# A change to a kernel

A Trainium2 kernel in raw Bass. Each change is traced through the code before it is run; then its result is given, and at the end why.

## The inputs

The reference program's inputs, by name, type and shape:

~~~text
x: float32 [1, 1024, 128]
ctx_1024: float32 [1, 6404, 128]
g_xattn: float32 [1]
g_ffn: float32 [1]
L0_xattn_Wq: float32 [128, 128]
L0_xattn_Wkv: float32 [16, 128]
L0_xattn_Wc: float32 [128, 128]
L0_ffn_rW1: float32 [128, 512]
L0_ffn_rb1: float32 [512]
L0_ffn_rW2: float32 [512, 512]
L0_ffn_rb2: float32 [512]
L0_ffn_rW3: float32 [512, 8]
L0_ffn_rb3: float32 [8]
L0_ffn_eW1: float32 [8, 128, 512]
L0_ffn_eb1: float32 [8, 512]
L0_ffn_eW2: float32 [8, 512, 128]
L0_ffn_eb2: float32 [8, 128]
~~~

## The kernel

This version passes the check below. Parts that the changes do not touch are left out, as marked.

~~~python
from contextlib import ExitStack
import concourse.bass as bass
from concourse import mybir
F32 = mybir.dt.float32
F32R = mybir.dt.float32r
BF16 = mybir.dt.bfloat16
U32 = mybir.dt.uint32
ALU = mybir.AluOpType
ACT = mybir.ActivationFunctionType
AX = mybir.AxisListType
P = 128
D = 128
TOK = 1024
NT = TOK // P
M = 6404
PAIRS = M // 2
NKV = -(-PAIRS // P)
TAIL = PAIRS - (NKV - 1) * P
H, DH = 16, 8
HALF = 512
NL = TOK // HALF
SCALE = 1.0 / (DH ** 0.5)
EPS = 1e-5
HID = 4 * D
KH = HID // P
E, TOPK = 8, 2
CAP = int(TOK / E * 1.25)
SLOTS = E * CAP
NS = SLOTS // P
NG, GH = 4, 4
RS = 32
W = 256
NQ = TOK // W
TQ = W // P
HB = HALF // W
NCH = 8
CH_ENDS = [2 * -(-PAIRS * (c + 1) // (2 * NCH)) for c in range(NCH)]
CHUNKS = [(0 if c == 0 else CH_ENDS[c - 1], CH_ENDS[c]) for c in range(NCH)]
CHUNK = max(e - b for b, e in CHUNKS)
MID = CHUNKS[NCH // 2][0]
NKG = -(-PAIRS // HALF)
LOWEST = -3.0e38
SEARCHED = NT - 2
STEP = CHUNKS[1][1] - CHUNKS[1][0]
LEAD = 5
FAR = 16384.0
def program(nc, x, ctx_mem, g_xattn, g_ffn, Wq, Wkv, Wc, rW1, rb1, rW2, rb2, rW3, rb3, eW1, eb1, eW2, eb2, out):
# ... lines 48 to 51 left out
    with ExitStack() as stack:
        def sb(name, shape, dt=F32):
            return stack.enter_context(nc.sbuf_tensor(name, shape, dt))
        def sem(name):
            return stack.enter_context(nc.semaphore(name))
        ps = stack.enter_context(nc.psum_tensor("ps", [P, 8 * HALF], F32))
        def bank(b, n=1):
            return ps[:, b * HALF:(b + n) * HALF]
        ident = sb("ident", [P, P])
# ... lines 61 to 64 left out
        C_WQ, C_WC, C_WKV, C_B, C_ROW = 0, 128, 256, 272, 320
# ... lines 66 to 85 left out
        def sba(name, shape, dt=F32):
            return attention.enter_context(nc.sbuf_tensor(name, shape, dt))
# ... lines 88 to 95 left out
        row10 = sba("row10", [1, E + 2])
        wk_rep = sba("wk_rep", [P, GH, RS])
        kd_blk = sba("kd_blk", [P, GH, HALF], F32R)
        q_rows = sba("q_rows", [P, NG, TOK], F32R)
        with ExitStack() as early:
            gain = early.enter_context(nc.sbuf_tensor("gain", [P, 3, CHUNK], F32))
            q_nat = early.enter_context(nc.sbuf_tensor("q_nat", [P, NT, D], F32))
            sel_hi = early.enter_context(nc.sbuf_tensor("sel_hi", [P, H, RS], F32R))
            sel_lo = early.enter_context(nc.sbuf_tensor("sel_lo", [P, H, RS], F32R))
            pick_p = early.enter_context(nc.sbuf_tensor("pick_p", [P, NT, P], BF16))
        k_blk = sba("k_blk", [P, GH, TOK], F32R)
        q_hi = sba("q_hi", [P, TOK], F32R)
        q_lo = sba("q_lo", [P, TOK], F32R)
# ... lines 109 to 123 left out
        diag = sba("diag", [P, P])
        id_row = sba("id_row", [P, TOK])
        own = sba("own", [P, P])
        not_earlier = sba("not_earlier", [P, P])
# ... lines 128 to 145 left out
        row_u = sba("row_u", [P, NT], U32)
        uses = sba("uses", [P, NT])
        weight_v = sba("weight_v", [P, NT])
        k_a = sba("k_a", [P, 2, P], F32R)
        rr = sba("rr", [P, 1])
        ge = sba("ge", [P, 8])
        k_low = sba("k_low", [P, 1])
        k_sgn = sba("k_sgn", [P, 1])
        k_one = sba("k_one", [P, 1])
        v_ext = sba("v_ext", [P, NT, RS])
        mx = sba("mx", [P, NT, H])
        nm_hi = shared[0:H, 0:TOK]
        nm_lo = shared[0:H, TOK:2 * TOK]
        kd_a = shared[:, 2 * TOK:2 * TOK + HALF]
        chosen = kd_blk[:].bitcast(F32)[:, 0:2, 0:CHUNK]
        m_rows = [nc.dram_tensor(f"m_rows{i}", [P * NCH, CHUNK], F32) for i in range(SEARCHED)]
        kv_flat = kv_nat[:].rearrange("p t two d -> p (t two d)")
        m_all = (kv_flat[:, 0:PAIRS], kv_flat[:, PAIRS:2 * PAIRS])
        probs = kv_flat[:, 0:8 * W].rearrange("p (a j l) -> p a j l", a=2, j=GH)
        av = kv_flat[:, 8 * W:16 * W].rearrange("p (a g l) -> p a g l", a=2, g=NG)
        mem = kv_flat[:, 16 * W:16 * W + TOK].rearrange("p (t d) -> p t d", t=NT)
        memT = kv_flat[:, 16 * W + TOK:16 * W + 2 * TOK]
        memT_d = kv_flat[:, 16 * W + 2 * TOK:16 * W + 2 * TOK + HALF]
        rise = kv_flat[:, 16 * W:16 * W + 4 * HALF].rearrange("p (b k) -> p b k", b=4)
        rden = sba("rden", [P, H])
        att = sba("att", [P, D])
        attT = sba("attT", [P, P])
        attention.close()
        routed = sb("routed", [P, NS, D])
        dT = sb("dT", [P, SLOTS])
        hh = sb("hh", [P, 2, KH, CAP])
        eoT = sb("eoT", [P, SLOTS])
        with ExitStack() as hidden:
            h1 = hidden.enter_context(nc.sbuf_tensor("h1", [P, KH, TOK], F32))
            h2 = hidden.enter_context(nc.sbuf_tensor("h2", [P, KH, TOK], F32))
        get = sb("get", [P, NS, TOK], F32R)
        r8 = sb("r8", [P, NT, E])
# ... lines 183 to 218 left out
        xn_rows = nc.dram_tensor("xn_rows", [TOK, D], F32)
# ... lines 220 to 238 left out
        s_p1 = sem("logits_for_max_ready"); s_p1u = sem("logits_for_max_used")
        s_nmrow = [sem(f"minus_max_row{L}") for L in range(NQ)]
        s_lg = sem("logits_ready"); s_ex = sem("probs_ready"); s_avd = sem("av_done"); s_avc = sem("av_copied")
        s_avT = sem("av_transposed"); s_att = sem("att_ready"); s_attT = sem("att_transposed"); s_attTs = sem("attT_copied")
        s_wc = sem("projected"); s_x1 = sem("x1_ready")
        s_dve = sem("dve_step"); s_dveb = sem("dve_attention_step"); s_pool = sem("pool_step")
# ... lines 245 to 255 left out
        KV_PIECE = 5
# ... lines 257 to 260 left out
        def item_of(e, k):
            return KH * e + k + turned_for[e].stop
        def item_of_turn(t):
            e = next(e for e in range(E) if t in turned_for[e])
            return KH * e + t
        combine_at = lambda i: ((0, 1, 2, 7)[i // 2] * HALF + (i % 2) * 2 * D)
        def turned_by(c):
            return 2 * -(-CHUNKS[c][1] // HALF)
        def turns_at(c):
            upto = [4, 6, 8, 10, 11, 13, 2 * NKG, 2 * NKG]
            return range(upto[c - 1], upto[c])
        def max_jobs(T):
            units = H // (2 if T <= 4 else 1)
            jobs = []
            for i in range(NT):
                jobs += [(i, u) for u in range(units)]
                if i:
                    jobs.insert(len(jobs) - units + 1, (i - 1, None))
            return jobs + [(NT - 1, None)]
        def by_rise(T, m):
            return max_jobs(T)[m][1] is not None and m in jobs_at(T, -1)
        def place_of(T, m):
            return m % (4 if m in jobs_at(T, -1) else 2)
        def rises_before(T, m):
            return sum(by_rise(T, k) for k in range(m))
        def heads_of(T, unit):
            hu = 2 if T <= 4 else 1
            g, j = divmod(unit * hu, GH)
            return g, j, j + hu
        def max_turns(T):
            jobs = max_jobs(T)
            return [jobs.index((TQ * (q + 1) - 1, None)) + 1 for q in range(NQ)]
        def jobs_at(T, step):
            n, steps = len(max_jobs(T)), NQ * NG * T
            def upto(x):
                return min(n, max_turns(T)[0] + LEAD + -(-(x + 1) * n // steps))
            return range(0 if step < 0 else upto(step - 1), upto(step))
        HIDDEN_AT = {0: [(1, 0)], 1: [(1, 1), (1, 2)], 2: [(1, 3)], 4: [(2, 0)], 6: [(2, 1)], 8: [(2, 2)]}
        def by_count(eng, emit):
            with eng.register("rows_" + str(eng.engine).split(".")[-1]) as reg:
                eng.wait_ge(s_count, 1)
                eng.reg_load(reg, n_rows[0:1, 0:1])
                n = eng.snap(reg, min_val=1, max_val=TOK)
                with eng.If(n <= 3 * P):
                    emit(3)
                with eng.Else():
                    with eng.If(n <= 4 * P):
                        emit(4)
                    with eng.Else():
                        emit(NT)
        @block.sync
        def _(sp):
# ... lines 313 to 331 left out
            def minus_max_rows(T):
                for q, done in enumerate(max_turns(T)):
                    sp.wait_ge(s_p1u, done)
                    cols = slice(q * W, (q + 1) * W)
                    for r, src in ((3 * DH, nm_hi), (3 * DH + 1, nm_lo)):
                        sp.dma_start(q_rows[r:P:RS, :, cols].bitcast(F32), src[:, cols].bitcast(F32)
                                     ).then_inc(s_nmrow[q], 16)
            by_count(sp, minus_max_rows)
# ... lines 340 to 349 left out
        def _(pool):
            n = [0]
            def link(ins):
                n[0] += 1
                ins.then_inc(s_pool, 1)
                pool.wait_ge(s_pool, n[0])
# ... lines 356 to 382 left out
            pool.tensor_scalar(first_row[:], rr[:], float(NCH), None, ALU.mult).then_inc(s_const, 1)
            for j in range(1, GH):
                link(pool.tensor_scalar(ge[:, j:j + 1], rr[:], float(RS), -float(RS), ALU.is_ge, ALU.mult))
                link(pool.tensor_tensor(rr[:], rr[:], ge[:, j:j + 1], ALU.add))
            for k, r in enumerate((DH, 2 * DH, 3 * DH, 3 * DH + 2)):
# ... lines 388 to 400 left out
            def gather_chunk(i):
                b2 = i % 2
                pool.wait_ge(s_cr, i + 1)
                pool.wait_ge(s_mst[i], 16 * NCH)
                pool.indirect_dma_start(out=chosen[:, b2, :], out_offset=None, in_=m_rows[i][:, :],
                                        in_offset=bass.IndirectOffsetOnAxis(ap=chunk_row[:, b2:b2 + 1], axis=0)
                                        ).then_inc(s_ch[b2], 16)
            def gather_pair(i):
                b2 = i % 2
                pool.wait_ge(s_at, i + 1)
                pool.indirect_dma_start(out=pair[:, b2, :], out_offset=None, in_=kv_pairs,
                                        in_offset=bass.IndirectOffsetOnAxis(ap=at[:, b2:b2 + 1], axis=0)
                                        ).then_inc(s_pair[b2], 16)
            def products_of(i):
                b2 = i % 2
                pool.wait_ge(s_pair[b2], 16 * (i // 2 + 1))
                link(pool.tensor_tensor(pair[:, b2, D:], pair[:, b2, D:], pair[:, b2, 0:D], ALU.subtract))
                pool.wait_ge(s_qn, i // 4 + 1)
                pool.tensor_tensor(pair[:, b2, 0:D], pair[:, b2, D:], q_nat[:, i, :], ALU.mult).then_inc(s_dots, 1)
            def index_of(i):
                link(pool.tensor_copy(at_f[:], at[:, i % 2:i % 2 + 1]))
                pool.wait_ge(s_dot, i + 1)
                link(pool.tensor_scalar(odd[:], dot[:, i % 2:i % 2 + 1], 0.0, None, ALU.is_gt))
                link(pool.tensor_scalar(idxf[:, i:i + 1], at_f[:], 2.0, odd[:, 0:1], ALU.mult, ALU.add))
                if i:
                    pool.wait_ge(s_row, i)
                pool.tensor_scalar(diag[:], ident[:], idxf[:, i:i + 1], None, ALU.mult).then_inc(s_diag, 1)
            def own_row(i):
                pool.wait_ge(s_rowc, i + 1)
                if i:
                    pool.wait_ge(s_hits, i)
                pool.tensor_tensor(own[:], id_row[:, i * P:(i + 1) * P], not_earlier[:], ALU.add).then_inc(s_own, 1)
            def first_of(i):
                pool.wait_ge(s_hits, i + 1)
                link(pool.tensor_tensor(hits_a[:, i:i + 1], hits_a[:, i:i + 1], hits_b[:, i:i + 1], ALU.add))
                link(pool.tensor_scalar(first[:, i:i + 1], hits_a[:, i:i + 1], 0.0, None, ALU.is_equal))
                pool.tensor_tensor(seen_f[:, i + 1:i + 2], seen_f[:, i:i + 1], first[:, i:i + 1], ALU.add
                                   ).then_inc(s_first, 1)
                pool.wait_ge(s_first, i + 1)
# ... lines 440 to 461 left out
            def gather(T):
                pool.wait_ge(s_idxc, 1)
                for t in range(T):
                    if t >= 4:
                        pool.wait_ge(s_mT, t - 3)
                    pool.indirect_dma_start(out=mem[:, t, :], out_offset=None, in_=kv,
                                            in_offset=bass.IndirectOffsetOnAxis(ap=row_u[:, t:t + 1], axis=0)
                                            ).then_inc(s_mem[t % 4], 16)
                    if t == 2:
                        pool.memset(k_blk[:].bitcast(F32)[:, :, 0:T * P], 0.0).then_inc(s_kz, 1)
# ... lines 472 to 497 left out
        def _(act):
# ... lines 499 to 508 left out
            act.wait_ge(s_cT, 1)
            act.copy(consts[:, 0:D], ps[:, 3 * HALF:3 * HALF + D]).then_inc(s_cs, 1)
            def round_kv(jobs):
                for k in jobs:
                    g, part = divmod(k, 2)
                    act.wait_ge(s_kvT, k + 1)
                    cols = slice(g * HALF, min((g + 1) * HALF, PAIRS))
                    act.copy(kvt_hi[part][:, cols], ps[:, (6 + part) * HALF:(6 + part) * HALF + cols.stop - cols.start]
                             ).then_inc(s_khi, 1)
            def copy_turned(half):
                act.wait_ge(s_xT, half + 1)
                act.copy(xnT[:, half * HALF:(half + 1) * HALF], bank(q_bank[half])).then_inc(s_xTs, 1)
            def round_q(half):
                act.wait_ge(s_qp, half + 1)
                act.copy(q_hi[:, half * HALF:(half + 1) * HALF], bank(q_bank[half])).then_inc(s_qhi, 1)
            def copy_q_nat(half):
                act.wait_ge(s_qnp, half + 1)
                act.copy(q_nat[:, 4 * half:4 * half + 4, :], bank(6).rearrange("p (t e) -> p t e", t=4)).then_inc(s_qn, 1)
            round_kv([0])
            copy_turned(0)
# ... lines 529 to 531 left out
            def index_row(i):
                act.wait_ge(s_row, i + 1)
                act.copy(id_row[:, i * P:(i + 1) * P], ps[:, 6 * HALF:6 * HALF + P]).then_inc(s_rowc, 1)
            def side_jobs(i):
                g, half = (i - 1) // NL, (i - 1) % NL
                act.wait_ge(s_q4, i)
                act.copy(q_rows[:, g, half * HALF:(half + 1) * HALF], bank(7)).then_inc(s_qa, 1)
            for i in range(NT):
                for c, (start, end) in enumerate(CHUNKS):
# ... lines 541 to 558 left out
                if i == 0:
                    copy_q_nat(0)
                    act.wait_ge(s_cT, 2)
                    act.copy(consts[:, D:C_ROW + 10], ps[:, 7 * HALF + D:7 * HALF + C_ROW + 10]).then_inc(s_cs, 1)
                    act.wait_ge(s_cs, 2)
                    act.activation(gates[:], consts[:, C_ROW + E:C_ROW + E + 2], ACT.Tanh).then_inc(s_cs, 1)
                    act.wait_ge(s_const, 5)
                    act.copy(wk_rep[:, :, 0:3 * DH].rearrange("p j (r d) -> p j r d", r=3),
                             consts[:, C_WKV:C_WKV + DH].unsqueeze(1).unsqueeze(1).broadcast_to([P, GH, 3, DH])
                             ).then_inc(s_cs, 1)
                    head_dims = ident[:].rearrange("p (h d) -> p h d", h=H)
                    for r in (0, 2):
                        act.copy(sel_hi[:, :, r * DH:(r + 1) * DH], head_dims).then_inc(s_cs, 1)
                    act.copy(sel_lo[:, :, DH:2 * DH], head_dims).then_inc(s_cs, 1)
            side_jobs(NT)
            index_row(NT - 2)
            index_row(NT - 1)
            def hidden_rows(layer, half, k):
                src, done, to, c = ((s_h1, s_h1s, h1, C_B + E * KH) if layer == 1 else
                                    (s_h2, s_h2s, h2, C_B + E * KH + KH))
                n = KH * half + k
                act.wait_ge(src, n + 1)
                act.activation(to[:, k, half * HALF:(half + 1) * HALF], bank(n % 4), ACT.Relu,
                               bias=consts[:, c + k:c + k + 1]).then_inc(done, 1)
            def attention_act(T):
                for t in range(T + 1):
                    if t < T:
                        act.wait_ge(s_mT, t + 1)
                        act.copy(memT[:, t * P:(t + 1) * P], ps[:, (t % 2) * HALF:(t % 2) * HALF + P]).then_inc(s_mTs, 1)
                    if t:
                        act.wait_ge(s_mkv, t)
# ... lines 590 to 593 left out
                                       scale=k_sgn[:, 0:1], bias=k_one[:, 0:1]).then_inc(s_ka, 1)
                act.wait_ge(s_kdp, 1)
                act.activation(kd_a[:, 0:T * P // 2], ps[:, 0:T * P // 2], ACT.Identity, scale=k_sgn[:, 0:1]
                               ).then_inc(s_kda, 1)
                steps, n = NG * T, 0
                def rise_of(m):
                    if by_rise(T, m):
                        act.wait_ge(s_p1d, rises_before(T, m) + 1)
                        w = (2 if T <= 4 else 1) * T * P // 2
                        b = (2 * place_of(T, m) + 1) * HALF
                        act.activation(rise[:, place_of(T, m), 0:w], ps[:, b:b + w], ACT.Relu).then_inc(s_p1r, 1)
                for m in jobs_at(T, -1):
                    rise_of(m)
                def copy_av(group):
                    q, g = divmod(group, NG)
                    act.wait_ge(s_avd, (group + 1) * T)
                    if q >= 2:
                        act.wait_ge(s_avT, TQ * (q - 1))
                    act.copy(av[:, q % 2, g, :], ps[:, 6 * HALF:6 * HALF + W]).then_inc(s_avc, 1)
                for period in range(1, NQ + 2):
                    for s in range(steps):
                        if period == NQ + 1 and s - 1 in HIDDEN_AT and s != 3:
                            for layer, k in HIDDEN_AT[s - 1]:
                                hidden_rows(layer, 0, k)
                        if period >= 2 and s >= 3 and (s - 3) % 4 == 0 and (s - 3) // 4 < TQ:
                            act.wait_ge(s_attT, TQ * (period - 2) + (s - 3) // 4 + 1)
                            act.copy(attT[:], ps[:, 7 * HALF:7 * HALF + P]).then_inc(s_attTs, 1)
                        take = jobs_at(T, (period - 1) * steps + s) if period <= NQ else ()
                        for m in take[:1]:
                            rise_of(m)
                        if period <= NQ:
                            u = (period - 1) * steps + s
                            if u >= 2:
                                act.wait_ge(s_avd, u - 1)
                            for b in range(GH // HB):
                                act.wait_ge(s_lg, n + 1)
                                act.activation(probs[:, u % 2, b * HB:(b + 1) * HB, :], bank(4 + n % 2), ACT.Exp,
                                               scale=SCALE).then_inc(s_ex, 1)
                                n += 1
                        for m in take[1:]:
                            rise_of(m)
                        u = (period - 1) * steps + s
                        if u and s % T == 0 and u // T <= NQ * NG:
                            copy_av(u // T - 1)
                        if period == NQ + 1 and s == 0:
                            act.wait_ge(s_xT, NL + 1)
                            act.copy(xnT[:, 0:HALF], bank(4)).then_inc(s_xTs, 1)
                        if period == NQ + 1 and s == 3:
                            for layer, k in HIDDEN_AT[s - 1]:
                                hidden_rows(layer, 0, k)
            by_count(act, attention_act)
            hidden_rows(2, 0, 3)
            act.wait_ge(s_xT, NL + 2)
            act.copy(xnT[:, HALF:], bank(5)).then_inc(s_xTs, 1)
            for k in range(KH):
                hidden_rows(1, 1, k)
            for k in range(KH):
                hidden_rows(2, 1, k)
            act.wait_ge(s_m8, NL)
            act.activation(e8[:], below_top[:], ACT.Exp).then_inc(s_e8, 1)
            for e in range(E + 2):
                for t in (turned_for[e] if e < E else ()):
                    act.wait_ge(s_dT, t + 1)
                    b = (3 + item_of_turn(t) % 2) * HALF
                    act.copy(dT[:, t * P:(t + 1) * P], ps[:, b:b + P]).then_inc(s_dTs, 1)
                for k in (range(KH) if e < E else ()):
                    if k == 0 and e >= 2:
# ... lines 661 to 672 left out
        def _(dve):
            n = [0]
            def link(ins):
                n[0] += 1
                ins.then_inc(s_dve, 1)
                dve.wait_ge(s_dve, n[0])
            def normalise(src, tiles, phase):
                dve.wait_ge(s_rstd, phase)
                for i in tiles:
                    dve.tensor_scalar(xn[:, i, :], src[:, i, :], mv[:, i, 0:1], rstd[:, i:i + 1],
                                      ALU.subtract, ALU.mult).then_inc(s_xn, 1)
# ... lines 684 to 697 left out
            def kvt_lows(jobs):
                for k in jobs:
                    g, part = divmod(k, 2)
                    dve.wait_ge(s_khi, k + 1)
                    cols = slice(g * HALF, min((g + 1) * HALF, PAIRS))
                    dve.tensor_tensor(kvt_lo[part][:, cols], ps[:, (6 + part) * HALF:(6 + part) * HALF + cols.stop - cols.start],
                                      kvt_hi[part][:, cols], ALU.subtract).then_inc(s_klo, 1)
            def low_q(half):
                dve.wait_ge(s_qhi, half + 1)
                cols = slice(half * HALF, (half + 1) * HALF)
                dve.tensor_tensor(q_lo[:, cols], bank(q_bank[half]), q_hi[:, cols], ALU.subtract).then_inc(s_qlo, 1)
            kvt_lows([0, 1])
            low_q(0)
            kvt_lows([2, 3])
            def dot_of(i):
                dve.wait_ge(s_dots, i + 1)
                dve.tensor_reduce(dot[:, i % 2:i % 2 + 1], pair[:, i % 2, 0:D], AX.X, ALU.add).then_inc(s_dot, 1)
            def hits_of(i):
                if i:
                    dve.wait_ge(s_diag, i + 1)
                    dve.wait_ge(s_rowc, i)
                    dve.wait_ge(s_hits, i)
                    dve.tensor_scalar(junk[:, P:P + i * P], id_row[:, 0:i * P], idxf[:, i:i + 1], 0.0, ALU.is_equal,
                                      ALU.add, accum_out=hits_a[:, i:i + 1])
                dve.wait_ge(s_own, i + 1)
                dve.tensor_scalar(junk[:, 0:P], own[:], idxf[:, i:i + 1], 0.0, ALU.is_equal, ALU.add,
                                  accum_out=hits_b[:, i:i + 1]).then_inc(s_hits, 1)
            def best_of(i, c):
                if i < SEARCHED:
                    return best[:, i % 2, 0, c:c + 1]
                return best[:, i % 2, 1 + c // 4, c % 4:c % 4 + 1]
            def find_in_chunk(i):
                b2 = i % 2
                dve.wait_ge(s_ch[b2], 16 * (i // 2 + 1))
                link(dve.max_index(at8[:, b2, 0, :], best8[:, b2, 0, :], chosen[:, b2, :]))
                dve.scalar_tensor_tensor(out=at[:, b2:b2 + 1], in0=chunk8[:, b2, 0:1], scalar=float(STEP),
                                         in1=at8[:, b2, 0, 0:1], op0=ALU.mult, op1=ALU.add).then_inc(s_at, 1)
            for i in range(NT):
                b2 = i % 2
                for c, (start, end) in enumerate(CHUNKS):
# ... lines 738 to 745 left out
                    dve.tensor_tensor_reduce(out=m_all[b2][:, start:end], in0=ps[:, b:b + end - start],
                                             in1=gain[:, m % 3, 0:end - start], scale=1.0, scalar=LOWEST,
                                             op0=ALU.add, op1=ALU.max, accum_out=best_of(i, c)).then_inc(s_scu, 1)
                    if c == 2 and i >= 2:
                        dot_of(i - 2)
# ... lines 751 to 825 left out
            link(dve.tensor_tensor(row_s[:], row_c[:, 0, :], row_c[:, 1, :], ALU.add))
            link(dve.scalar_tensor_tensor(out=row_f[:], in0=pad[:], scalar=id_row[:, 0:1], in1=row_s[:],
                                          op0=ALU.mult, op1=ALU.add))
            link(dve.tensor_copy(row_u[:], row_f[:]))
            dve.sem_inc(s_idxc, 1)
            def attention_dve(T):
                n = [0]
                def link(ins):
                    n[0] += 1
                    ins.then_inc(s_dveb, 1)
                    dve.wait_ge(s_dveb, n[0])
                for t in range(T):
                    n[0] += 1
                    if t:
                        dve.wait_ge(s_dveb, n[0] - 1)
                    dve.tensor_scalar(junk[:], id_row[:], row_f[:, t:t + 1], 0.0, ALU.is_equal, ALU.add,
                                      accum_out=uses[:, t:t + 1]).then_inc(s_dveb, 1)
                dve.wait_ge(s_dveb, n[0])
# ... lines 844 to 846 left out
                for t in range(T):
# ... lines 848 to 852 left out
                    c, b, bv = slice(t * P, (t + 1) * P), (2 + t % 2) * HALF, (4 + t % 2) * HALF
                    for j in range(GH):
                        r = slice(RS * j, RS * (j + 1))
                        dve.scalar_tensor_tensor(out=k_blk[r, j, c], in0=ps[r, b:b + P], scalar=k_low[r, 0:1],
                                                 in1=k_a[r, t % 2, :].bitcast(F32), op0=ALU.mult, op1=ALU.add)
                    dve.tensor_copy(v_ext[:, t, DH:DH + 1], weight_v[:, t:t + 1])
                    dve.tensor_scalar(v_ext[:, t, 0:DH], ps[:, bv:bv + DH], weight_v[:, t:t + 1], None, ALU.mult
                                      ).then_inc(s_kb, 1)
                dve.wait_ge(s_kdp, 1)
                dve.wait_ge(s_kda, 1)
                for j in range(GH):
                    r = slice(RS * j, RS * (j + 1))
                    last = dve.scalar_tensor_tensor(out=kd_blk[r, j, 0:hk], in0=ps[r, 0:hk], scalar=k_low[r, 0:1],
                                                    in1=kd_a[r, 0:hk].bitcast(F32), op0=ALU.mult, op1=ALU.add)
                last.then_inc(s_kdb, 1)
                jobs, steps = max_jobs(T), NG * T
                hu = 2 if T <= 4 else 1
                def max_job(m):
                    i, unit = jobs[m]
                    dve.wait_ge(s_p1, m + 1)
                    if unit is not None and by_rise(T, m):
                        dve.wait_ge(s_p1r, rises_before(T, m) + 1)
                        g, j0, j1 = heads_of(T, unit)
                        for j in range(j0, j1):
                            b, k = 2 * place_of(T, m) * HALF + (j - j0) * hk, slice((j - j0) * hk, (j - j0 + 1) * hk)
                            last = dve.tensor_tensor_reduce(out=rise[:, place_of(T, m), k], in0=ps[:, b:b + hk],
                                                            in1=rise[:, place_of(T, m), k], scale=1.0, scalar=LOWEST,
                                                            op0=ALU.add, op1=ALU.max,
                                                            accum_out=mx[:, i, NG * j + g:NG * j + g + 1])
                        last.then_inc(s_p1u, 1)
                    elif unit is not None:
                        g, j0, j1 = heads_of(T, unit)
                        if hu == 2:
                            sc = bank(2 * place_of(T, m), 2).rearrange("p (h k) -> p h k", h=2)[:, :, 0:T * P]
                            to = mx[:, i, :].rearrange("p (j g) -> p j g", j=GH)[:, j0:j1, g]
                        else:
                            sc, to = bank(2 * place_of(T, m), 2), mx[:, i, NG * j0 + g:NG * j0 + g + 1]
                        dve.tensor_reduce(to, sc, AX.X, ALU.max).then_inc(s_p1u, 1)
                    else:
                        c = slice(i * P, (i + 1) * P)
                        mt = ps[0:H, 2 * place_of(T, m) * HALF:2 * place_of(T, m) * HALF + P]
                        link(dve.tensor_scalar(nm_hi[:, c], mt, -1.0, None, ALU.mult))
                        dve.scalar_tensor_tensor(out=nm_lo[:, c], in0=mt, scalar=-1.0, in1=nm_hi[:, c].bitcast(F32),
                                                 op0=ALU.mult, op1=ALU.subtract).then_inc(s_p1u, 1)
                for m in jobs_at(T, -1):
                    max_job(m)
                for period in range(1, NQ + 2):
                    for s in range(steps):
                        if period >= 2 and s >= 2 and s % 2 == 0 and (s - 2) // 4 < TQ:
                            i = TQ * (period - 2) + (s - 2) // 4
                            if (s - 2) % 4 == 0:
                                dve.wait_ge(s_avT, i + 1)
                                a = bank(7).rearrange("p (h d) -> p h d", h=H)
                                link(dve.reciprocal(rden[:], a[:, :, DH]))
                                dve.tensor_tensor(att[:].rearrange("p (h d) -> p h d", h=H), a[:, :, 0:DH],
                                                  rden[:].unsqueeze(2).broadcast_to([P, H, DH]), ALU.mult
                                                  ).then_inc(s_att, 1)
                            else:
                                dve.wait_ge(s_wc, i + 1)
                                dve.scalar_tensor_tensor(out=x1[:, i, :], in0=ps[:, 7 * HALF:7 * HALF + D],
                                                         scalar=gates[:, 0:1], in1=x_sb[:, i, :],
                                                         op0=ALU.mult, op1=ALU.add).then_inc(s_x1, 1)
                                dve.wait_ge(s_x1, i + 1)
                                link(dve.bn_stats(stats[:, i, :], x1[:, i, :]))
                                link(dve.bn_aggr(mv[:, i, :], stats[:, i, :]))
                                if i % 4 == 3:
                                    t = slice(i - 3, i + 1)
                                    dve.tensor_scalar(var_eps[:, t], mv[:, t, 1], EPS, None, ALU.add).then_inc(s_ve, 1)
                        if period == NQ and s == 1:
                            normalise(x1, range(4), NL + 1)
                        for m in (jobs_at(T, (period - 1) * steps + s) if period <= NQ else ()):
                            max_job(m)
            by_count(dve, attention_dve)
            normalise(x1, range(4, NT), NL + 2)
            for half in range(NL):
# ... lines 928 to 932 left out
                for i in range(4 * half, 4 * half + 4):
                    n[0] += 1
                    dve.max(m8[:, i, :], r8[:, i, :]).then_inc(s_dve, 1)
                dve.wait_ge(s_dve, n[0])
                dve.tensor_tensor(below_top[:, t, :], m8[:, t, :], m8[:, t, 0:1].broadcast_to([P, 4, 8]), ALU.subtract
# ... lines 938 to 992 left out
            link(dve.scalar_tensor_tensor(out=info[:, 0, :], in0=info_id[:, 1, :], scalar=float(P), in1=info_id[:, 0, :],
                                          op0=ALU.mult, op1=ALU.add))
            dve.tensor_scalar(tok_row[:], info[:, 0, :], -1.0, 0.0, ALU.add, ALU.max).then_inc(s_tokr, 1)
            link(dve.tensor_copy(weight_b[:, 0], weight[:]))
            link(dve.tensor_tensor(weight_r[:, 0], weight[:], weight_b[:, 0], ALU.subtract))
# ... lines 998 to 1026 left out
            def out_rows(c):
                t, b = slice(2 * c, 2 * c + 2), combine_at(2 * c)
                low = ps[:, b:b + HALF].rearrange("p (t k d) -> p t k d", t=2, k=2)[:, :, 1, :]
                dve.wait_ge(s_acc, c + 1)
                dve.tensor_tensor(fin[:, t, :], low, acc[:, t, :], ALU.add).then_inc(s_fin, 2)
# ... lines 1032 to 1040 left out
        def _(pe):
# ... lines 1042 to 1059 left out
            def turn_x(half):
                pe.wait_ge(s_xn, 4 * (half + 1))
                for t in range(4):
                    last = pe.transpose(ps[:, q_bank[half] * HALF + t * P:q_bank[half] * HALF + (t + 1) * P],
                                        xn[:, 4 * half + t, :], ident[:])
                last.then_inc(s_xT, 1)
            def project_q(half):
                pe.wait_ge(s_xTs, half + 1)
                pe.matmul(bank(q_bank[half]), consts[:, C_WQ:C_WQ + D], xnT[:, half * HALF:(half + 1) * HALF],
                          start=True, stop=True).then_inc(s_qp, 1)
            def project_q_nat(half):
                pe.wait_ge(s_qlo, half + 1)
                for t in range(4):
                    last = pe.matmul(ps[:, 6 * HALF + t * P:6 * HALF + (t + 1) * P],
                                     xnT[:, half * HALF + t * P:half * HALF + (t + 1) * P], consts[:, C_WQ:C_WQ + D],
                                     start=True, stop=True)
                last.then_inc(s_qnp, 1)
# ... lines 1077 to 1085 left out
            def small_operands():
                pe.wait_ge(s_const, 2)
                pe.wait_ge(s_small, 16 * 9)
                pe.wait_ge(s_klo, 2 * NKG)
                pe.transpose(ps[:, b7 + C_WC:b7 + C_WC + D], wc_nat[:], ident[:])
                pe.transpose(ps[:, b7 + C_WKV:b7 + C_WKV + 2 * DH], wkv_nat[:], ident[0:2 * DH, 0:2 * DH])
                nb = E * KH + 2 * KH + E
                pe.transpose(ps[:, b7 + C_B:b7 + C_B + nb], bias_nat[:], ident[0:nb, 0:nb])
                pe.matmul(ps[:, b7 + C_ROW:b7 + C_ROW + 10], ones[0:1, :], row10[:], start=True, stop=True
                          ).then_inc(s_cT, 1)
            def keep_clock(b, n, some):
                for _ in range(n):
                    pe.matmul(bank(b), some[:], some[:].unsqueeze(1).broadcast_to([P, 4, P]), start=True, stop=True)
            def index_row(i):
                pe.wait_ge(s_diag, i + 1)
                if i:
                    pe.wait_ge(s_rowc, i)
                else:
                    pe.wait_ge(s_qn, NL)
                pe.matmul(ps[:, 6 * HALF:6 * HALF + P], ones[:], diag[:], start=True, stop=True).then_inc(s_row, 1)
            def side_jobs(i):
                g, half = (i - 1) // NL, (i - 1) % NL
                heads, cols = slice(GH * g, GH * (g + 1)), slice(half * HALF, (half + 1) * HALF)
                pe.wait_ge(s_cs, 7)
                pe.wait_ge(s_qlo, half + 1)
                if i >= 2:
                    pe.wait_ge(s_qa, i - 1)
                pe.matmul(bank(7), sel_hi[:, heads, :].rearrange("p j r -> p (j r)"), q_hi[:, cols], start=True, stop=False)
                pe.matmul(bank(7), sel_lo[:, heads, :].rearrange("p j r -> p (j r)"), q_lo[:, cols], start=False, stop=True
                          ).then_inc(s_q4, 1)
            for i in range(NT):
                q_h, q_l = q_hi[:, i * P:(i + 1) * P], q_lo[:, i * P:(i + 1) * P]
                for c, (start, end) in enumerate(CHUNKS):
# ... lines 1119 to 1125 left out
                    if m >= 3:
                        pe.wait_ge(s_scu, m - 2)
                    for part, done in ((1, s_scd), (0, s_sc)):
                        b = (2 * (m % 3) + part) * HALF
                        o = ps[:, b:b + end - start]
                        hi, lo = kvt_hi[part][:, start:end], kvt_lo[part][:, start:end]
                        pe.matmul(o, q_h, hi, start=True, stop=False)
                        pe.matmul(o, q_h, lo, start=False, stop=False)
# ... lines 1134 to 1168 left out
            def hidden_products(layer, half, k):
                n = KH * half + k
                cols = slice(half * HALF, (half + 1) * HALF)
                if layer == 1:
                    if half:
                        pe.wait_ge(s_h2s, n - 3)
                    pe.matmul(bank(n % 4), rw1_sb[:, k * P:(k + 1) * P], xnT[:, cols], start=True, stop=True
                              ).then_inc(s_h1, 1)
                    return
                pe.wait_ge(s_h1s, KH * (half + 1))
                for c in range(KH):
                    last = pe.matmul(bank(n % 4), rw2_sb[:, c, k * P:(k + 1) * P], h1[:, c, cols],
                                     start=(c == 0), stop=(c == KH - 1))
                last.then_inc(s_h2, 1)
            def turn_xn(half):
                pe.wait_ge(s_xn, NT + 4 * (half + 1))
                for t in range(4):
                    last = pe.transpose(ps[:, (4 + half) * HALF + t * P:(4 + half) * HALF + (t + 1) * P],
                                        xn[:, 4 * half + t, :], ident[:])
                last.then_inc(s_xT, 1)
            def attention_pe(T):
# ... lines 1190 to 1202 left out
                        b, bv = (2 + k % 2) * HALF, (4 + k % 2) * HALF
                        pe.matmul(ps[:, b:b + P], wk_rep[:].rearrange("p j r -> p (j r)"), memT[:, k * P:(k + 1) * P],
                                  start=True, stop=True)
                        pe.matmul(ps[:, bv:bv + DH], memT[:, k * P:(k + 1) * P], consts[:, C_WKV + DH:C_WKV + 2 * DH],
                                  start=True, stop=True).then_inc(s_mkv, 1)
                        keep_clock(6, 2, all_b)
                hk = T * P // 2
                pe.wait_ge(s_md, 1)
                pe.matmul(ps[:, 0:hk], wk_rep[:].rearrange("p j r -> p (j r)"), memT_d[:, 0:hk], start=True, stop=True
                          ).then_inc(s_kdp, 1)
                keep_clock(6, 7, all_b)
                pe.wait_ge(s_kb, T)
                pe.wait_ge(s_kdb, 1)
                pe.wait_ge(s_qa, NT)
                jobs, steps, n = max_jobs(T), NG * T, 0
                hu = 2 if T <= 4 else 1
                def weigh(u):
                    group, t = divmod(u, T)
                    pe.wait_ge(s_ex, (GH // HB) * (u + 1))
                    if t == 0 and group:
                        pe.wait_ge(s_avc, group)
                    for j in range(GH):
                        last = pe.matmul(ps[RS * j:RS * (j + 1), 6 * HALF:6 * HALF + W], v_ext[:, t, :],
                                         probs[:, u % 2, j, :], start=(t == 0), stop=(t == T - 1),
                                         skip_group_check=True)
                    last.then_inc(s_avd, 1)
                def max_job(m):
                    i, unit = jobs[m]
                    opening = len(jobs_at(T, -1))
                    if m < opening:
                        if m >= 4:
                            pe.wait_ge(s_p1u, m - 3)
                    else:
                        pe.wait_ge(s_p1u, max(opening, m - 1))
                    if unit is None:
                        pe.wait_ge(s_p1u, m if m == len(jobs) - 1 else m - 1)
                        pe.transpose(ps[0:H, 2 * place_of(T, m) * HALF:2 * place_of(T, m) * HALF + P], mx[:, i, :], ident[:]
                                     ).then_inc(s_p1, 1)
                        return
                    g, j0, j1 = heads_of(T, unit)
                    if by_rise(T, m):
                        for b, keys, done in ((2 * place_of(T, m) + 1, kd_blk, s_p1d), (2 * place_of(T, m), k_blk, s_p1)):
                            o = ps[:, b * HALF:b * HALF + hu * hk].rearrange("p (j k) -> p j k", j=hu)
                            pe.matmul(o, q_rows[:, g, i * P:(i + 1) * P], keys[:, j0:j1, 0:hk], start=True, stop=True
                                      ).then_inc(done, 1)
                        return
                    for j in range(j0, j1):
                        for c in range(0, T * P, HALF):
                            w = min(HALF, T * P - c)
                            b = 2 * place_of(T, m) + j - j0 + c // HALF
                            last = pe.matmul(ps[:, b * HALF:b * HALF + w], q_rows[:, g, i * P:(i + 1) * P],
                                             k_blk[:, j, c:c + w], start=True, stop=True)
                    last.then_inc(s_p1, 1)
                for m in jobs_at(T, -1):
                    max_job(m)
                for period in range(1, NQ + 2):
                    for s in range(steps):
                        take = jobs_at(T, (period - 1) * steps + s) if period <= NQ else ()
                        for m in take[:1]:
                            max_job(m)
                        if period <= NQ:
                            q = period - 1
                            g, t = divmod(s, T)
                            if s == 0:
                                pe.wait_ge(s_nmrow[q], 32)
                            if period == 1 and s == 0:
                                pe.wait_ge(s_p1u, len(jobs_at(T, -1)))
                            for b in range(GH // HB):
                                if n >= 2:
                                    pe.wait_ge(s_ex, n - 1)
                                for j in range(b * HB, (b + 1) * HB):
                                    col = (4 + n % 2) * HALF + (j - b * HB) * W
                                    last = pe.matmul(ps[:, col:col + W], k_blk[:, j, t * P:(t + 1) * P],
                                                     q_rows[:, g, q * W:(q + 1) * W], start=True, stop=True)
                                last.then_inc(s_lg, 1)
                                n += 1
                        for m in take[1:]:
                            max_job(m)
                        u = (period - 1) * steps + s
                        if 1 <= u <= NQ * steps:
                            weigh(u - 1)
                        if period == NQ + 1 and s == 0:
                            turn_xn(0)
                            pe.wait_ge(s_w, 16 * 5)
                            pe.wait_ge(s_p1u, len(jobs))
                            pe.wait_ge(s_nmrow[NQ - 1], 32)
                            pe.wait_ge(s_xTs, NL + 1)
                        if period >= 2 and s >= 1 and (s - 1) // 4 < TQ:
                            i = TQ * (period - 2) + (s - 1) // 4
                            part = (s - 1) % 4
                            if part == 0:
                                pe.wait_ge(s_avc, NG * (period - 1))
                                if i:
                                    pe.wait_ge(s_x1, i)
                                for g in range(NG):
                                    last = pe.transpose(ps[:, b7 + g * P:b7 + (g + 1) * P],
                                                        av[:, period % 2, g, (i % TQ) * P:(i % TQ + 1) * P], ident[:])
                                last.then_inc(s_avT, 1)
                            elif part == 1:
                                pe.wait_ge(s_att, i + 1)
                                pe.transpose(ps[:, b7:b7 + P], att[:], ident[:]).then_inc(s_attT, 1)
                            elif part == 2:
                                pe.wait_ge(s_attTs, i + 1)
                                pe.matmul(ps[:, b7:b7 + D], attT[:], consts[:, C_WC:C_WC + D], start=True, stop=True
                                          ).then_inc(s_wc, 1)
                        if period == NQ + 1:
                            for layer, k in HIDDEN_AT.get(s, ()):
                                hidden_products(layer, 0, k)
# ... lines 1311 to 1316 left out
            def router_products(tiles):
                for i in tiles:
                    pe.wait_ge(s_h2s, KH * (i // 4 + 1))
                    for c in range(KH):
                        o = (6 + i // 4) * HALF + (i % 4) * E
                        last = pe.matmul(ps[:, o:o + E], h2[:, c, i * P:(i + 1) * P],
                                         rw3_sb[:, c, :], start=(c == 0), stop=(c == KH - 1))
                    last.then_inc(s_r, 1)
# ... lines 1325 to 1343 left out
            def slot_free(item):
                if item >= 2:
                    before = item - 2
                    e = next(e for e in range(E) if before < KH * (e + 1) + turned_for[e].stop)
                    first = KH * e + turned_for[e].start
                    if before - first < len(turned_for[e]):
                        pe.wait_ge(s_dTs, turned_for[e].start + before - first + 1)
                    else:
                        pe.wait_ge(s_e1s, before - turned_for[e].stop + 1)
            def turn_routed(e):
                for t in turned_for[e]:
                    pe.wait_ge(s_rt[t], 16)
                    slot_free(item_of_turn(t))
                    b = (3 + item_of_turn(t) % 2) * HALF
                    pe.transpose(ps[:, b:b + P], routed[:, t, :], ident[:]).then_inc(s_dT, 1)
            turn_routed(0)
            rows_done = 0
            for e in range(E + 3):
# ... lines 1362 to 1384 left out
                if e >= 3 and e - 3 in groups:
                    rows_done += len(done_with[e - 3])
                if e >= 2 and e - 2 in groups:
                    pe.wait_ge(s_e2s, e - 1)
# ... lines 1389 to 1405 left out
_INS = ['x', 'ctx_1024', 'g_xattn', 'g_ffn', 'L0_xattn_Wq', 'L0_xattn_Wkv', 'L0_xattn_Wc', 'L0_ffn_rW1', 'L0_ffn_rb1',
        'L0_ffn_rW2', 'L0_ffn_rb2', 'L0_ffn_rW3', 'L0_ffn_rb3', 'L0_ffn_eW1', 'L0_ffn_eb1', 'L0_ffn_eW2', 'L0_ffn_eb2']
def kernel(**inputs):
# ... lines 1409 to 1414 left out
    for name in _INS:
        a = _np.ascontiguousarray(inputs[name])
        arrays[f"in_{name}_dram"] = a
        args.append(nc.dram_tensor(f"in_{name}_dram", a.shape, _mybir.dt.from_np(a.dtype), kind="ExternalInput").ap())
    args.append(nc.dram_tensor("out_0_dram", (1, TOK, D), _mybir.dt.float32, kind="ExternalOutput").ap())
# ... lines 1420 to 1423 left out
~~~

## The check

Each version is built for the chip and then run in the instruction-level simulator with its race detector on. The run must end, and the outputs must be finite and agree with the reference within bounds. A version can fail by a data race, a semaphore race, a deadlock, NaN or inf, wrong values, a read of memory that it has not written, or a refusal by the build. The simulator fills memory that was never written with NaN and refuses most reads of bytes that still belong to an earlier tile.

## Change 1, to the kernel above

~~~diff
--- before.py
+++ after.py
@@ -161,7 +161,7 @@
         m_rows = [nc.dram_tensor(f"m_rows{i}", [P * NCH, CHUNK], F32) for i in range(SEARCHED)]
         kv_flat = kv_nat[:].rearrange("p t two d -> p (t two d)")
         m_all = (kv_flat[:, 0:PAIRS], kv_flat[:, PAIRS:2 * PAIRS])
-        probs = kv_flat[:, 0:8 * W].rearrange("p (a j l) -> p a j l", a=2, j=GH)
+        probs = [kv_flat[:, c:c + GH * W].rearrange("p (j l) -> p j l", j=GH) for c in (0, GH * W, 20 * W)]
         av = kv_flat[:, 8 * W:16 * W].rearrange("p (a g l) -> p a g l", a=2, g=NG)
         mem = kv_flat[:, 16 * W:16 * W + TOK].rearrange("p (t d) -> p t d", t=NT)
         memT = kv_flat[:, 16 * W + TOK:16 * W + 2 * TOK]
@@ -281,6 +281,13 @@
             return max_jobs(T)[m][1] is not None and m in jobs_at(T, -1)
         def place_of(T, m):
             return m % (4 if m in jobs_at(T, -1) else 2)
+        def weighed_at(T, u):
+            steps = NQ * NG * T
+            if u == steps:
+                return range(steps - 1, steps)
+            return range(max(0, u - 2), u) if u % 2 and u < steps else range(0)
+        def context_from(period):
+            return 2 if period <= NQ else 1
         def rises_before(T, m):
             return sum(by_rise(T, k) for k in range(m))
         def heads_of(T, unit):
@@ -609,32 +616,35 @@
                     act.wait_ge(s_avd, (group + 1) * T)
                     if q >= 2:
                         act.wait_ge(s_avT, TQ * (q - 1))
-                    act.copy(av[:, q % 2, g, :], ps[:, 6 * HALF:6 * HALF + W]).then_inc(s_avc, 1)
+                    o = 6 * HALF + (group % 2) * W
+                    act.copy(av[:, q % 2, g, :], ps[:, o:o + W]).then_inc(s_avc, 1)
                 for period in range(1, NQ + 2):
                     for s in range(steps):
                         if period == NQ + 1 and s - 1 in HIDDEN_AT and s != 3:
                             for layer, k in HIDDEN_AT[s - 1]:
                                 hidden_rows(layer, 0, k)
-                        if period >= 2 and s >= 3 and (s - 3) % 4 == 0 and (s - 3) // 4 < TQ:
-                            act.wait_ge(s_attT, TQ * (period - 2) + (s - 3) // 4 + 1)
+                        r = s - context_from(period) - 2
+                        if period >= 2 and r >= 0 and r % 4 == 0 and r // 4 < TQ:
+                            act.wait_ge(s_attT, TQ * (period - 2) + r // 4 + 1)
                             act.copy(attT[:], ps[:, 7 * HALF:7 * HALF + P]).then_inc(s_attTs, 1)
                         take = jobs_at(T, (period - 1) * steps + s) if period <= NQ else ()
                         for m in take[:1]:
                             rise_of(m)
                         if period <= NQ:
                             u = (period - 1) * steps + s
-                            if u >= 2:
-                                act.wait_ge(s_avd, u - 1)
+                            if u >= 3:
+                                act.wait_ge(s_avd, u - 2)
                             for b in range(GH // HB):
                                 act.wait_ge(s_lg, n + 1)
-                                act.activation(probs[:, u % 2, b * HB:(b + 1) * HB, :], bank(4 + n % 2), ACT.Exp,
+                                act.activation(probs[u % 3][:, b * HB:(b + 1) * HB, :], bank(4 + n % 2), ACT.Exp,
                                                scale=SCALE).then_inc(s_ex, 1)
                                 n += 1
                         for m in take[1:]:
                             rise_of(m)
                         u = (period - 1) * steps + s
-                        if u and s % T == 0 and u // T <= NQ * NG:
-                            copy_av(u // T - 1)
+                        for v in weighed_at(T, u):
+                            if v % T == T - 1:
+                                copy_av(v // T)
                         if period == NQ + 1 and s == 0:
                             act.wait_ge(s_xT, NL + 1)
                             act.copy(xnT[:, 0:HALF], bank(4)).then_inc(s_xTs, 1)
@@ -898,9 +908,10 @@
                     max_job(m)
                 for period in range(1, NQ + 2):
                     for s in range(steps):
-                        if period >= 2 and s >= 2 and s % 2 == 0 and (s - 2) // 4 < TQ:
-                            i = TQ * (period - 2) + (s - 2) // 4
-                            if (s - 2) % 4 == 0:
+                        r = s - context_from(period) - 1
+                        if period >= 2 and r >= 0 and r % 2 == 0 and r // 4 < TQ:
+                            i = TQ * (period - 2) + r // 4
+                            if r % 4 == 0:
                                 dve.wait_ge(s_avT, i + 1)
                                 a = bank(7).rearrange("p (h d) -> p h d", h=H)
                                 link(dve.reciprocal(rden[:], a[:, :, DH]))
@@ -1218,12 +1229,13 @@
                 hu = 2 if T <= 4 else 1
                 def weigh(u):
                     group, t = divmod(u, T)
+                    o = 6 * HALF + (group % 2) * W
                     pe.wait_ge(s_ex, (GH // HB) * (u + 1))
-                    if t == 0 and group:
-                        pe.wait_ge(s_avc, group)
+                    if t == 0 and group >= 2:
+                        pe.wait_ge(s_avc, group - 1)
                     for j in range(GH):
-                        last = pe.matmul(ps[RS * j:RS * (j + 1), 6 * HALF:6 * HALF + W], v_ext[:, t, :],
-                                         probs[:, u % 2, j, :], start=(t == 0), stop=(t == T - 1),
+                        last = pe.matmul(ps[RS * j:RS * (j + 1), o:o + W], v_ext[:, t, :],
+                                         probs[u % 3][:, j, :], start=(t == 0), stop=(t == T - 1),
                                          skip_group_check=True)
                     last.then_inc(s_avd, 1)
                 def max_job(m):
@@ -1279,17 +1291,18 @@
                         for m in take[1:]:
                             max_job(m)
                         u = (period - 1) * steps + s
-                        if 1 <= u <= NQ * steps:
-                            weigh(u - 1)
+                        for v in weighed_at(T, u):
+                            weigh(v)
                         if period == NQ + 1 and s == 0:
                             turn_xn(0)
                             pe.wait_ge(s_w, 16 * 5)
                             pe.wait_ge(s_p1u, len(jobs))
                             pe.wait_ge(s_nmrow[NQ - 1], 32)
                             pe.wait_ge(s_xTs, NL + 1)
-                        if period >= 2 and s >= 1 and (s - 1) // 4 < TQ:
-                            i = TQ * (period - 2) + (s - 1) // 4
-                            part = (s - 1) % 4
+                        r = s - context_from(period)
+                        if period >= 2 and r >= 0 and r // 4 < TQ:
+                            i = TQ * (period - 2) + r // 4
+                            part = r % 4
                             if part == 0:
                                 pe.wait_ge(s_avc, NG * (period - 1))
                                 if i:
~~~

### Trace

1. The hunks, in order.
 - `probs`: one two-slot view (columns 0..2047 of `kv_flat`) becomes three slices of GH*W = 1024 columns, starting at 0, 1024 and 20*W = 5120.
 - New helpers `weighed_at` and `context_from`.
 - ACT: `copy_av` reads bank 6 at column `(group % 2) * W`. The attT copy is shifted by `context_from`. Exp waits `s_avd >= u - 2` from u = 3 and writes `probs[u % 3]`. Copies follow `weighed_at`.
 - DVE: the context steps (rden, att, x1) are shifted.
 - PE: `weigh` writes bank 6 at column `(group % 2) * W`, and its wait at t == 0 becomes `s_avc >= group - 1` from group 2. The call sites follow `weighed_at`, and the context steps are shifted.

2. Third probs slot, columns 5120..6143. `av` holds 2048..4095, `mem` 4096..5119, `memT` 5120..6143, `memT_d` 6144..6655, and `rise` 4096..6143. So the slot lies on all of `memT` and on rise places 2 and 3. Does anything still use them? The slot is first written at u = 2. PE reads `memT` in the k/v matmuls, before any logits in its stream, and matmuls complete in program order. ACT's exp waits on `s_lg`, so it follows those reads. `memT_d` is read after `s_md`, whose producer is in left-out lines, and PE waits for it before the same logits.

3. Rise places 2 and 3 are used only in opening jobs (`by_rise` requires `m in jobs_at(T, -1)`). Before the first logits PE runs `pe.wait_ge(s_p1u, len(jobs_at(T, -1)))`, and DVE increments `s_p1u` on the last instruction of each job. Exp at u = 2 follows through `s_lg`. This closes. The slot ends at 6144, inside the 6404 columns that `m_all` already covers.

4. Which units are weighed, and when? u = 0: none. u = 1: 0. u = 3: 1, 2. u = 5: 3, 4. Even v goes at u = v + 1, odd v at u = v + 2. The total N = 16T is even: u = N-1 takes N-3 and N-2, u = N takes N-1, and beyond N the range is empty. Every unit is weighed once and in order, so the `s_avd` counts remain right.

5. Probs reuse. Exp u overwrites the slot of unit u - 3 and waits for `s_avd >= u - 2`, which is weigh(u-3) complete. At u = 3: `s_avd >= 1`, unit 0. At u = 4: 2, unit 1. Correct. Weigh(v) waits `s_ex >= 2(v+1)`, both exps of v.

6. Can PE and ACT block each other? Exp u needs weigh(u-3), issued at PE step u-2 or u-1. PE step u-1 needs exps only up to u-2. `copy_av` at ACT step u needs the weighing of PE step u, which needs exps up to u-1, already ahead of it in ACT's stream. At u = N, PE weighs N-1 and ACT copies group 15 before its wait for `s_xT`. There is no cycle.

7. Context shift. For periods 2..4: the last group of query block q has its last unit 4Tq - 1, odd, weighed at u = 4Tq + 1, which is s = 1 of the next period. ACT copies it in that step. PE part 0 runs at s = 2 with `s_avc >= NG * (period - 1)`. DVE takes rden/att at s = 3, PE part 1 at s = 3, ACT attT at s = 4, PE part 2 at s = 4, DVE x1 at s = 5. Each consumer is placed as before relative to its producer. The second tile ends at DVE s = 9, below the smallest step count NG*3 = 12. In period 5 the offset is 1 and group 15 is copied at s = 0. This closes.

8. `av` reuse: `copy_av` with q >= 2 waits `s_avT >= TQ*(q-1)`. Those transposes sit in period q, while the copy sits in period q+1 or later. This closes.

9. Bank 6 bits. Group g+1's `start=True` clears has_written for the whole bank in each written quadrant. Is group g still accumulating? No: its unit T-1 is issued before it on PE. Only bits are cleared, so its data survives. The two halves are columns 0..255 and 256..511 of one 2 KiB bank, and each half is rewritten only after `s_avc >= group - 1`, the copy of group-2. No bytes are lost.

10. Bank 6 as a bank: may ACT's copy of group g-1 run while PE writes group g? Formerly `if t == 0 and group: pe.wait_ge(s_avc, group)` held PE back. Now for g = 1 there is no `s_avc` wait, and for g >= 2 only the copy of g-2 is required. The other ordering is `s_ex`.
 - T = 3, g = 1: unit 2 is weighed at u = 3, and `copy_av(0)` follows ACT's exps of u = 3. Unit 3 is weighed at u = 5, after PE has waited `s_ex >= 10` for the logits of u = 5. Those exps are behind the copy in ACT's strict FIFO. Ordered, by luck of parity.
 - T = 3, g = 2: units 5 and 6 are both weighed at u = 7. Weigh(6) waits `s_ex >= 14` (exps through u = 6) and `s_avc >= 1` (copy of group 0). `copy_av(1)` is issued by ACT after the exps of u = 7 and waits `s_avd >= 6`, met by weigh(5). Neither the copy nor weigh(6) waits for the other.

11. The same for the other branches. T = 4, g = 1: units 3 and 4 are both at u = 5. The copy waits `s_avd >= 4`, while weigh(4) waits only `s_ex >= 10`, met by the exps of u = 4. T = 8, g = 1: units 7 and 8 at u = 9, alike. Every branch of `by_count` therefore has such group boundaries, each time g*T is even, whatever the row count is.

12. Are the accesses in one bank and quadrant? The copy reads `ps[:, o:o+W]`, all 128 partitions of bank 6. The four matmuls write partitions 32j..32j+31, all four quadrants of bank 6. The Trainium skill's PSUM page states that a TensorE write and a ScalarE read in one bank and quadrant at once collide even at disjoint columns, that the chip does not arbitrate, and that the reader mostly gets wrong data. Disjoint halves do not separate them.

13. Could timing keep them apart? Weigh(5) and weigh(6) are adjacent on PE, and weigh(5)'s last increment is exactly what can release ACT's copy. If the copy is already waiting, it starts while weigh(6) streams. If ACT is still in its exps, PE may finish first. No semaphore decides between the two. The later logits' `s_ex` wait orders only PE instructions after weigh(6).

14. Other shared banks. Logits use 4 and 5, maxima 0..3, and context 7, each with its old waits. `turn_xn(0)` into bank 4 follows weigh(N-1), which waits for every exp. Hidden rows use banks 0..3 after `s_p1u >= len(jobs)`. Whether `h1` aliases the new slot depends on partly omitted allocations, but ACT writes `h1` after `s_h1`, behind all weighing on PE.

15. Weighing: the schedule, the three probs slots and the byte-level reuse all close. One fault remains, the unordered `copy_av(g-1)` against the first `weigh` of group g in bank 6. It is first met at g = 1 (T = 4 or 8) or g = 2 (T = 3). A deadlock or a wrong value by overwriting has no support. The forecast is a data race by PSUM bank conflict. The doubt is whether the detector judges by bank or only by bytes.

Verdict before the run: it fails with a data race (chance of passing: 29 in 100).

### Result

The version failed with a data race.

~~~text
PsumBankConflict: PSUM bank conflict (core 0): Activation READ(ps) and the earlier PE WRITE(ps) both use PSUM bank 6, partitions 0-31, and nothing orders them: the earlier instruction is PE instruction #690 and engine Activation is only synchronized with PE instructions through #689.
Prior Instruction I-5583 :  PE Matmult wait:S[av_copied]>=1 out=[dt.float32@ps_set+3072:[[4096, 32], [1, 256]]] in=[dt.float32@kv_nat_set:[[6656, 128], [1, 256]], dt.float32@v_ext_set:[[256, 128], [1, 32]]] start_tensor_calc=True stop_tensor_calc=False tile_size=(128, 32) tile_position=(0, 0) 
Current Instruction I-1064 : ACT TensorCopy wait:S[av_done]>=6 out=[dt.float32@kv_nat_set+2304:[[6656, 128], [1, 256]]] in=[dt.float32@ps_set+3328:[[4096, 128], [1, 256]]]  update:S[av_copied]++1
  Fil
~~~

## Trying a fix

Step 10 found this fault. PE #690 (I-5583, `av_copied` >= 1, column 3072) is `weigh(6)`; ACT I-1064 (`av_done` >= 6, column 3328) is `copy_av(1)`, synchronized with PE only through #689. The first weigh of each group must wait for the preceding group's copy.

~~~diff
--- before.py
+++ after.py
@@ -1232,6 +1232,6 @@
                     o = 6 * HALF + (group % 2) * W
                     pe.wait_ge(s_ex, (GH // HB) * (u + 1))
-                    if t == 0 and group >= 2:
-                        pe.wait_ge(s_avc, group - 1)
+                    if t == 0 and group:
+                        pe.wait_ge(s_avc, group)
                     for j in range(GH):
                         last = pe.matmul(ps[RS * j:RS * (j + 1), o:o + W], v_ext[:, t, :],
~~~

Waiting for `s_avc >= group` puts every write of a group after the previous copy, in all branches. No cycle appears: at u = 7 ACT's exps need only logits already issued and `s_avd >= 5`, and `copy_av(1)` needs only `weigh(5)`, ahead of the new wait. Three probs slots and paired weighing remain. Allocations and DMAs in left-out lines may hide a later conflict with the third slot, which keeps some doubt. Chance of passing: 85 in 100.

The patched version passed the check.

The run confirms that `pe.wait_ge(s_avc, group)` cures the conflict and that the check finds no deadlock or other fault on the path that ran; the patched version was not run on a chip. Paired weighing and three `probs` slots stay. Given up is the overlap of a group's copy with the next group's first weighing, so PE can wait inside a batch. The two column halves in bank 6 no longer serve a purpose; one range at `6 * HALF` would do.

## Why change 1 failed

The deciding rule is in the message and in the Trainium skill's PSUM page: two engines on one bank and quadrant collide even at disjoint columns. The kernel before the change kept them apart with `if t == 0 and group: pe.wait_ge(s_avc, group)`. On a chip an overlap in time raises PSUM_COLLISION and can spoil the read (not run).

The trace in hindsight. The forecast was right, by the right cause. Step 10 decided it and named the very pair. Its claim that the g = 1 boundary at T = 3 is ordered fits the report, which names the next one.

Step 14 is false in "maxima 0..3": opening jobs use `m % 4` places of two banks, so banks 0..7. The wait `pe.wait_ge(s_p1u, len(jobs_at(T, -1)))` before the first logits still closes it.

The result settles step 15's doubt: between two engines in PSUM the detector judges by bank and quadrant, not by bytes. The patched version passed with the third `probs` slot and the `weighed_at` schedule unchanged, which agrees with steps 2 to 6. The `memT_d` remark in step 2 and the `h1` remark in step 14 touched left-out lines. No message shows the T = 4 and T = 8 branches running, so for them the argument rests on the code.

To carry over. When a PSUM accumulator is double-buffered by columns within one bank and the wait for the evacuating copy is relaxed by one group, check the copy of the previous group against the next group's first matmul by bank and quadrant, above all where one batch of matmuls crosses the group boundary.
